# A change to a kernel

A Trainium2 kernel in raw Bass. Each change is traced through the code before it is run; then its result is given, and at the end why.

## The inputs

The reference program's inputs, by name, type and shape:

~~~text
x: float32 [50000, 128]
src: int32 [25000]
dst: int32 [25000]
edge_attr_64: float32 [25000, 64]
L0_gnn_W: float32 [256, 128]
L0_gnn_b: float32 [128]
L1_gnn_W_node: float32 [128, 128]
L1_gnn_b_node: float32 [128]
L1_gnn_W_edge: float32 [64, 128]
L1_gnn_b_edge: float32 [128]
L1_gnn_W_att: float32 [384, 1]
L1_gnn_b_att: float32 [1]
L1_gnn_W_m1: float32 [320, 128]
L1_gnn_b_m1: float32 [128]
L1_gnn_W_m2: float32 [128, 128]
L1_gnn_b_m2: float32 [128]
L1_gnn_W_m3: float32 [128, 128]
L1_gnn_b_m3: float32 [128]
~~~

## The kernel

This version passes the check below. Parts that the changes do not touch are left out, as marked.

~~~python
from contextlib import ExitStack
import concourse.bass as bass
from concourse import mybir
F32 = mybir.dt.float32
I32 = mybir.dt.int32
U8 = mybir.dt.uint8
BF16 = mybir.dt.bfloat16
ALU = mybir.AluOpType
ACT = mybir.ActivationFunctionType
AX_X = mybir.AxisListType.X
P = 128
TPG = 4
GE = TPG * P
SLOTS = 4
KW = 252
EPS = 1e-5
SKIP = 1 << 20
LOWEST = -3.0e38
RSQRT_SEED = 0x5F3759DF
class Steps:
    def __init__(self, eng, sem):
        self.eng, self.sem, self.n = eng, sem, 0
    def inc(self, ins):
        ins.then_inc(self.sem, 1)
        self.n += 1
    def wait(self, later=0):
        self.eng.wait_ge(self.sem, self.n - later)
class LoopSteps:
    def __init__(self, eng, sem):
        self.eng, self.sem, self.base, self.n = eng, sem, 0, 0
    def inc(self, ins):
        ins.then_inc(self.sem, 1)
        self.n += 1
    def wait(self, later=0):
        self.eng.wait_ge(self.sem, self.base + (self.n - later))
    def enter(self, i, per_body):
        self.before, self.per_body = self.base + self.n, per_body
        self.base, self.n = self.before + i * per_body, 0
    def leave(self, trips):
        assert self.n == self.per_body, (self.n, self.per_body)
        self.base, self.n = self.before + trips * self.per_body, 0
def over(eng, signal, n, each=1):
    if n < 0:
        return
    if isinstance(signal, list):
        eng.wait_ge(signal[n % SLOTS], each * (n // SLOTS + 1))
    else:
        eng.wait_ge(signal, each * (n + 1))
def in_order(groups, stages):
    first = min(lag for lag, _ in stages)
    for m in range(first, groups + max(lag for lag, _ in stages)):
        for lag, stage in stages:
            if 0 <= m - lag < groups:
                stage(m - lag)
def gnn_kernel(nc, x, edge_attr, W, idx_in, src_pad, dst_pad, eaT_in, wpack, out):
    N, C = x.shape
    E, DE = edge_attr.shape
    TILES = -(-E // GE) * TPG
    G = TILES // TPG
    EP = TILES * P
    KT = -(-EP // KW)
    LAST = G - 1
    TAIL = E - (TILES - 1) * P
    assert C == P and 0 < TAIL <= P and KT <= P and dst_pad.shape[0] == KT * KW + 1
    def mirrored(n):
        return LAST - n
    with ExitStack() as ctx:
        def sb(name, shape, dt=F32):
            return ctx.enter_context(nc.sbuf_tensor(name, shape, dt))
        def sem(name):
            return ctx.enter_context(nc.semaphore(name))
        def ring(name):
            return [sem(f"{name}{u}") for u in range(SLOTS)]
        def all_over(eng, signal, each=1):
            for n in range(G - SLOTS, G) if isinstance(signal, list) else (LAST,):
                over(eng, signal, n, each)
        src_sorted = nc.dram_tensor("src_sorted", [EP, 1], I32).ap()
        dst_sorted = nc.dram_tensor("dst_sorted", [KT * KW + 1, 1], I32).ap()
        edge_attr_sorted = nc.dram_tensor("edge_attr_sorted", [EP, DE], F32).ap()
        eaT_sorted = nc.dram_tensor("eaT_sorted", [DE, EP], F32).ap()
        same_dram = nc.dram_tensor("same_dram", [1, KT * KW + 1], U8).ap()
        table = nc.dram_tensor("table", [2 * EP, C], F32).ap()
        wp = sb("wp", list(wpack.shape))
        ident = sb("ident", [P, P])
        ones = sb("ones", [P, P])
        idx_raw = sb("idx_raw", [P, 3, TILES], I32)
        rows = sb("rows", [KT, 4, KW], I32)
        same_row = sb("same_row", [KT, 2, KW])
        same_u8 = sb("same_u8", [KT, KW], U8)
        zero_u8 = sb("zero_u8", [1, 1], U8)
        key = sb("key", [KT, 2, KW])
        key_parts = sb("key_parts", [KT, 2, KW + 1], BF16)
        key_first = sb("key_first", [KT, 1])
        descents = sb("descents", [P, 1])
        unsorted = sb("unsorted", [1, 1], I32)
        same = sb("same", [P, TILES])
        is_last = sb("is_last", [P, TILES])
        idx_src = sb("idx_src", [P, TILES], I32)
        idx_dst = sb("idx_dst", [P, TILES], I32)
        idx_out = sb("idx_out", [P, TILES], I32)
        idx_y = sb("idx_y", [P, TILES], I32)
        src_key = sb("src_key", [P, TILES])
        own_row = sb("own_row", [P, TILES], I32)
        signs = sb("signs", [P, TILES])
        key_base = sb("key_base", [P, TILES])
        found_i = sb("found_i", [P, TILES], I32)
        found = sb("found", [P, TILES])
        pad_mask = sb("pad_mask", [P, 1])
        own = sb("own", [P, 1])
        counts = sb("counts", [P, 6])
        ranks = sb("ranks", [P, TILES], I32)
        rank_now = sb("rank_now", [P, 1], I32)
        src_now = sb("src_now", [P, 1], I32)
        dst_now = sb("dst_now", [P, 1], I32)
        big = sb("big", [P, EP])
        xs = sb("xs", [P, SLOTS, GE])
        xd = sb("xd", [P, SLOTS, GE])
        aux = sb("aux", [P, SLOTS, GE])
        flags = sb("flags", [P, KT * KW + 1], U8)
        xn = sb("xn", [P, 2, 2 * GE])
        hs = sb("hs", [P, 2, GE])
        hd = sb("hd", [P, 2, GE])
        m_a = sb("m_a", [P, 2, GE])
        run = sb("run", [P, 2, GE])
        compared = sb("compared", [P, TPG, KW], BF16)
        logits = sb("logits", [P, TILES])
        exps = sb("exps", [P, TILES])
        sm = sb("sm", [P, 4])
        mrow = sb("mrow", [1, 2])
        W_Y = 2 * TPG
        W_ALL = 3 * TPG
        bst = sb("bst", [P, 2, W_ALL, 6])
        diff = sb("diff", [P, 2, W_ALL])
        var = sb("var", [P, 2, W_ALL])
        newton = sb("newton", [P, 2, 2, W_ALL])
        mean = sb("mean", [P, 2, 2, W_ALL])
        rstd = sb("rstd", [P, 2, 2, W_ALL])
        y_scale = sb("y_scale", [P, TILES])
        y_shift = sb("y_shift", [P, TILES])
        lower = hs[:, 0, 0:P]
        square = hs[:, 0, P:2 * P]
        below = xn[:, :, :].rearrange("p a b -> p (a b)").bitcast(U8)
        ea_now = hd[:, 0, 0:DE]
        bank = [ctx.enter_context(nc.psum_tensor(f"bank{i}", [P, 512], F32)) for i in range(8)]
        def reach(n):
            u = n % SLOTS
            return m_a[0:KT, u // 2, :].bitcast(BF16)[:, u % 2 * GE:(u % 2 + 1) * GE]
        def weight(name):
            rows_, first, width = W[name]
            return wp[0:rows_, first:first + width]
        s_fill = sem("s_fill")
        s_index = sem("s_index")
        s_weights = sem("s_weights")
        s_ident0 = sem("s_ident0")
        s_ident = sem("s_ident")
        s_ones = sem("s_ones")
        s_const = sem("s_const")
        s_dve = sem("s_dve")
        s_link = sem("s_link")
        s_descents = sem("s_descents")
        s_descents_sum = sem("s_descents_sum")
        s_unsorted = sem("s_unsorted")
        s_idx = sem("s_idx")
        s_same = sem("s_same")
        s_flags_dram = sem("s_flags_dram")
        s_flags = sem("s_flags")
        s_keys = sem("s_keys")
        s_wdiff = sem("s_wdiff")
        s_u = sem("s_u")
        s_u_in = sem("s_u_in")
        s_copy = sem("s_copy")
        s_issue = sem("s_issue")
        s_run0 = sem("s_run0")
        u_dst_in = sem("u_dst_in")
        u_step = sem("u_step")
        u_lower0 = sem("u_lower0")
        u_lower = sem("u_lower")
        u_ranked = sem("u_ranked")
        u_in = sem("u_in")
        u_taken = sem("u_taken")
        u_out = sem("u_out")
        u_pads = sem("u_pads")
        u_turned = sem("u_turned")
        u_index = sem("u_index")
        a_src = ring("a_src")
        a_gathered = ring("a_gathered")
        a_kept = ring("a_kept")
        a_reach = sem("a_reach")
        a_keys = sem("a_keys")
        a_signs = sem("a_signs")
        a_copied = sem("a_copied")
        a_normed = sem("a_normed")
        a_turned = sem("a_turned")
        a_relu = sem("a_relu")
        a_msg = sem("a_msg")
        a_biased = sem("a_biased")
        a_max = sem("a_max")
        a_back = sem("a_back")
        a_y = sem("a_y")
        a_spilled = ring("a_spilled")
        a_links_y = sem("a_links_y")
        normed_y = sem("normed_y")
        s_idx_y = sem("s_idx_y")
        s_ones_row = sem("s_ones_row")
        b_ea = ring("b_ea")
        b_gathered = ring("b_gathered")
        b_normed = sem("b_normed")
        b_turned_y = sem("b_turned_y")
        b_turned = sem("b_turned")
        b_hd = sem("b_hd")
        b_hs = sem("b_hs")
        b_first = sem("b_first")
        b_g1 = sem("b_g1")
        b_turned_g = sem("b_turned_g")
        b_kept_g = sem("b_kept_g")
        b_second = sem("b_second")
        b_g2 = sem("b_g2")
        s_logits = sem("s_logits")
        s_max = sem("s_max")
        s_maxT = sem("s_maxT")
        s_max1 = sem("s_max1")
        s_maxb = sem("s_maxb")
        s_negmax = sem("s_negmax")
        s_exps = sem("s_exps")
        s_sum = sem("s_sum")
        s_inv = sem("s_inv")
        c_wide = sem("c_wide")
        c_y = ring("c_y")
        c_third = sem("c_third")
        c_msg = sem("c_msg")
        c_alpha = sem("c_alpha")
        c_wm = sem("c_wm")
        c_sum = sem("c_sum")
        c_back = sem("c_back")
        c_out = sem("c_out")
        c_scattered = ring("c_scattered")
        def flat(a):
            return a.rearrange("(o n) -> o n", o=1)
        def column(a):
            return a.rearrange("(n o) -> n o", o=1)
        def tile(buf, u, j):
            return buf[:, u, j * P:(j + 1) * P]
        def segment(n):
            return big[:, n * GE:(n + 1) * GE]
        def by_tile(a):
            return a.rearrange("p (j c) -> p j c", c=C)
        def table_rows(first, n):
            return table[first + n * GE:first + (n + 1) * GE, :].rearrange("(p j) c -> p j c", p=P)
        block = ctx.enter_context(nc.Block())
        DST_PIECE = E // 5
        assert E % DST_PIECE == 0
        PIECE = 8 * P
        PIECES = N // PIECE
        assert (N - PIECES * PIECE) % 16 == 0
        LATE = 9
        A_GATHERS = 2 * TPG * 16
        GATHERS = TPG * 16
        QUARTER = EP // 4
        @block.sync
        def _(sp):
            def rows_in(dst, done):
                whole_rows, all_keys = KW * (KT - 1), KW * KT
                sp.dma_start(rows[:, 0, :], dst[0:all_keys].rearrange("(t k) -> t k", k=KW)).then_inc(done, 16)
                sp.dma_start(rows[:, 1, :], dst[1:all_keys + 1].rearrange("(t k) -> t k", k=KW)).then_inc(done, 16)
                sp.dma_start(rows[1:KT, 2, :], dst[0:whole_rows].rearrange("(t k) -> t k", k=KW)).then_inc(done, 16)
                sp.dma_start(rows[1:KT, 3, :], dst[1:whole_rows + 1].rearrange("(t k) -> t k", k=KW)
                             ).then_inc(done, 16)
            sp.dma_start(idx_raw[:, :, :], idx_in).then_inc(s_index, 16)
            sp.wait_ge(s_fill, 2)
            rows_in(dst_pad, s_index)
            def phases(src, eaT):
                sp.wait_ge(s_same, 1)
                sp.dma_start(same_dram[:, 0:1], zero_u8[:, :]).then_inc(s_flags_dram, 16)
                sp.dma_start(same_dram[0, 1:1 + KT * KW].rearrange("(t k) -> t k", k=KW), same_u8[:, :]
                             ).then_inc(s_flags_dram, 16)
                def flags_in(first, end):
                    sp.dma_start(flags[:, first:end], same_dram[:, first:end].broadcast_to([P, end - first])
                                 ).then_inc(s_flags, 16)
                def copy_x(first, rows_):
                    sp.dma_start(out[first:first + rows_, :].rearrange("(a b) c -> a (b c)", a=16),
                                 x[first:first + rows_, :].rearrange("(a b) c -> a (b c)", a=16)
                                 ).then_inc(s_copy, 16)
                def copy_piece(i):
                    if i < PIECES:
                        copy_x(i * PIECE, PIECE)
                    elif i == PIECES:
                        copy_x(PIECES * PIECE, N - PIECES * PIECE)
                def src_a(n):
                    over(sp, a_reach, n - SLOTS)
                    sp.dma_start(aux[0:KT, n % SLOTS, :].bitcast(I32),
                                 src[:, n * GE:(n + 1) * GE].broadcast_to([KT, GE])).then_inc(a_src[n % SLOTS], 16)
                    if n == 0:
                        sp.wait_ge(s_flags_dram, 16 * 2)
                        flags_in(0, SLOTS * GE + 1)
                    if n == SLOTS - 1:
                        flags_in(SLOTS * GE + 1, KT * KW + 1)
                def keep_xs(n):
                    over(sp, a_gathered, n, A_GATHERS)
                    sp.dma_start(table_rows(EP, n), by_tile(xs[:, n % SLOTS, :])).then_inc(a_kept[n % SLOTS], 16)
                def copy_a(n):
                    if n % 2 == 0:
                        copy_piece(n // 2)
                def spill(n):
                    over(sp, a_y, n)
                    over(sp, a_spilled, n - SLOTS, 16)
                    sp.dma_start(table_rows(0, n), by_tile(segment(n))).then_inc(a_spilled[n % SLOTS], 16)
                in_order(G, [(2, keep_xs), (0, src_a), (2, copy_a), (9, spill)])
                def ea_b(n):
                    u = n % SLOTS
                    over(sp, b_first, n - SLOTS, 2)
                    sp.dma_start(aux[0:DE, u, :], eaT[:, mirrored(n) * GE:(mirrored(n) + 1) * GE]
                                 ).then_inc(b_ea[u], 16)
                def copy_b(n):
                    if n % 2 == 0:
                        copy_piece(G // 2 + 1 + n // 2)
                all_over(sp, a_reach)
                in_order(G, [(0, ea_b), (SLOTS, copy_b)])
                def y_c(n):
                    over(sp, c_out, n - SLOTS)
                    sp.dma_start(by_tile(xd[:, n % SLOTS, :]), table_rows(0, n)).then_inc(c_y[n % SLOTS], 16)
                all_over(sp, a_normed)
                all_over(sp, a_copied)
                all_over(sp, a_spilled, 16)
                in_order(G, [(0, y_c)])
            sp.wait_ge(s_unsorted, 1)
            with sp.If(sp.value_load(unsorted[0:1, 0:1], min_val=0, max_val=EP) > 0):
                sp.dma_start(src_sorted[E:EP, :], column(src_pad[E:EP])).then_inc(u_pads, 16)
                sp.dma_start(dst_sorted[E:KT * KW + 1, :], column(dst_pad[E:KT * KW + 1])).then_inc(u_pads, 16)
                sp.dma_start(eaT_sorted[:, E:EP], eaT_in[:, E:EP]).then_inc(u_pads, 16)
                for c in range(0, E, DST_PIECE):
                    sp.dma_start(big[:, c:c + DST_PIECE].bitcast(I32),
                                 flat(dst_pad[c:c + DST_PIECE]).broadcast_to([P, DST_PIECE])).then_inc(u_dst_in, 16)
                sp.wait_ge(u_out, 48 * TILES)
                sp.wait_ge(u_pads, 48)
                def turn(t, n):
                    sp.dma_start(eaT_sorted[:, bass.ds(t * P, n)].rearrange("d p -> p d"),
                                 edge_attr_sorted[bass.ds(t * P, n), :], allow_slow_non_contiguous=True
                                 ).then_inc(u_turned, 16)
                with sp.Fori(0, TILES - 1) as t:
                    turn(t, P)
                turn(TILES - 1, TAIL)
                sp.wait_ge(u_turned, 16 * TILES)
                sp.wait_ge(s_descents, 1)
                rows_in(dst_sorted.rearrange("n o -> (n o)"), u_index)
                src1, dst1 = src_sorted.rearrange("n o -> (n o)"), dst_sorted.rearrange("n o -> (n o)")
                for q, a in ((0, src1[0:EP]), (1, dst1[0:EP]), (2, dst1[1:EP + 1])):
                    sp.dma_start(idx_raw[:, q, :], a.rearrange("(t p) -> p t", p=P), allow_slow_non_contiguous=True
                                 ).then_inc(u_index, 16)
                phases(src_sorted.rearrange("n o -> o n"), eaT_sorted)
            with sp.Else():
                phases(flat(src_pad), eaT_in)
        @block.gpsimd
        def _(pool):
            last_row = pool.to_reg(N - 1)
            pool.memset(rows[0:1, 2, :], -1).then_inc(s_fill, 1)
            pool.memset(rows[0:1, 3, :], -2).then_inc(s_fill, 1)
            pool.memset(ident[:, :], 0.0)
            pool.memset(pad_mask[:, :], 0.0).then_inc(s_ident0, 1)
            pool.wait_ge(s_ident0, 1)
            pool.affine_select(out=ident[:, :], in_=ident[:, :], compare_op=ALU.not_equal, fill=1.0, base=0,
                               pattern=[[-1, P]], channel_multiplier=1).then_inc(s_ident, 1)
            pool.affine_select(out=pad_mask[:, :], in_=pad_mask[:, :], compare_op=ALU.is_gt, fill=LOWEST / 4,
                               base=TAIL, pattern=[[0, 1]], channel_multiplier=-1).then_inc(s_const, 1)
            pool.iota(own_row[:, :], pattern=[[P, TILES]], base=EP, channel_multiplier=1).then_inc(s_const, 1)
            def issue():
                pool.sem_inc(s_issue, 1)
            def gather(n, m, buf, index, source, done):
                u = n % SLOTS
                for j in range(TPG):
                    c = m * TPG + j
                    pool.indirect_dma_start(tile(buf, u, j), None, source,
                                            bass.IndirectOffsetOnAxis(ap=index[:, c:c + 1], axis=0)
                                            ).then_inc(done[u], 16)
            last_edge = pool.to_reg(E - 1)
            pool.wait_ge(s_unsorted, 1)
            with pool.If(pool.value_load(unsorted[0:1, 0:1], min_val=0, max_val=EP) > 0):
                pool.memset(lower, 1.0).then_inc(u_lower0, 1)
                pool.wait_ge(u_lower0, 1)
                pool.affine_select(out=lower, in_=lower, compare_op=ALU.is_gt, fill=0.0, base=0,
                                   pattern=[[-1, P]], channel_multiplier=1).then_inc(u_lower, 1)
                pool.wait_ge(u_ranked, 1)
                def place(t, n):
                    pool.dma_start(ea_now[0:n, :], edge_attr[bass.ds(t * P, n), :]).then_inc(u_in, 16)
                    pool.dma_start(src_now[0:n, :], column(src_pad[bass.ds(t * P, n)])).then_inc(u_in, 16)
                    pool.dma_start(dst_now[0:n, :], column(dst_pad[bass.ds(t * P, n)])).then_inc(u_in, 16)
                    pool.tensor_copy(rank_now[:, :], ranks[:, bass.ds(t, 1)]).then_inc(u_taken, 1)
                    pool.wait_ge(u_taken, t + 1)
                    pool.wait_ge(u_in, t * 48 + 48)
                    issue()
                    for buf, dram in ((ea_now, edge_attr_sorted), (src_now[:, :], src_sorted),
                                      (dst_now[:, :], dst_sorted)):
                        pool.indirect_dma_start(dram, bass.IndirectOffsetOnAxis(ap=rank_now[:, 0:1], axis=0), buf,
                                                None, bounds_check=last_edge, oob_is_err=False
                                                ).then_inc(u_out, 16)
                    pool.wait_ge(u_out, t * 48 + 48)
                    issue()
                with pool.Fori(0, TILES - 1) as t:
                    place(t, P)
                place(TILES - 1, TAIL)
            def gather_a(n):
                over(pool, a_normed, n - SLOTS)
                over(pool, a_copied, n - SLOTS)
                over(pool, a_kept, n - SLOTS, 16)
                issue()
                gather(n, n, xs, idx_src, x, a_gathered)
                gather(n, n, xd, idx_dst, x, a_gathered)
            pool.wait_ge(s_idx, 1)
            in_order(G, [(0, gather_a)])
            all_over(pool, a_normed)
            all_over(pool, a_kept, 16)
            all_over(pool, a_spilled, 16)
            pool.wait_ge(s_idx_y, 1)
            def gather_b(n):
                over(pool, b_normed, n - SLOTS)
                issue()
                gather(n, mirrored(n), xs, idx_y, table, b_gathered)
            in_order(G, [(0, gather_b)])
            pool.wait_ge(s_copy, 16 * (PIECES + 1))
            def scatter_c(n):
                u = n % SLOTS
                over(pool, c_out, n)
                issue()
                for j in range(TPG):
                    c = n * TPG + j
                    pool.indirect_dma_start(out, bass.IndirectOffsetOnAxis(ap=idx_out[:, c:c + 1], axis=0),
                                            tile(aux, u, j), None, bounds_check=last_row, oob_is_err=False
                                            ).then_inc(c_scattered[u], 16)
# ... lines 428 to 430 left out
        def _(dve):
# ... lines 432 to 436 left out
            dve.memset(key_parts[:, 1, KW:KW + 1], float(KW))
            dve.memset(run[:, 1, GE - 1:GE], 0.0).then_inc(s_run0, 1)
            dve.wait_ge(s_run0, 1)
            dve.memset(key_parts[0:1, 1, KW:KW + 1], 0.0).then_inc(s_run0, 1)
            def gather_indices():
                dve.tensor_scalar(idx_src[:, :], idx_raw[:, 0, :], 0.0, float(N - 1), ALU.max, ALU.min)
                dve.tensor_scalar(idx_dst[:, :], idx_raw[:, 1, :], 0.0, float(N - 1), ALU.max, ALU.min)
# ... lines 444 to 490 left out
            st.inc(dve.tensor_tensor(same_row[:, 1, :], rows[:, 2, :], rows[:, 3, :], ALU.is_equal))
            st.wait()
            dve.tensor_copy(same_u8[:, :], same_row[:, 0, :]).then_inc(s_same, 1)
            for q in range(2):
                ins = dve.scalar_tensor_tensor(out=key[:, q, :], in0=rows[:, 2 * q, :], scalar=2.0,
                                               in1=same_row[:, q, :], op0=ALU.mult, op1=ALU.subtract)
            st.inc(ins)
            st.wait()
            st.inc(dve.tensor_tensor(key[:, 0, :], key[:, 0, :], key[:, 1, :], ALU.subtract))
            st.wait()
            st.inc(dve.tensor_scalar(rows[:, 0, :], key[:, 0, :], 256.0, None, ALU.add))
            st.wait()
            st.inc(dve.tensor_scalar(rows[:, 0, :], rows[:, 0, :], 511, None, ALU.bitwise_and))
            st.wait()
            st.inc(dve.tensor_scalar(key[:, 1, :], rows[:, 0, :], -256.0, None, ALU.add))
            st.wait()
            dve.tensor_copy(key_parts[:, 1, 0:KW], key[:, 1, :])
            dve.tensor_tensor(key_parts[:, 0, 0:KW], key[:, 0, :], key[:, 1, :], ALU.subtract)
            dve.wait_ge(s_run0, 2)
            st.inc(dve.tensor_tensor(same[:, :], idx_raw[:, 1, :], idx_raw[:, 2, :], ALU.is_equal))
            st.wait()
            dve.scalar_tensor_tensor(out=idx_out[:, :], in0=same[:, :], scalar=float(SKIP),
                                     in1=idx_raw[:, 1, :], op0=ALU.mult, op1=ALU.add).then_inc(s_keys, 1)
            dve.wait_ge(s_weights, 16)
            dve.tensor_tensor(weight("w0_dst"), weight("w0_dst"), weight("w0_src"), ALU.subtract
                              ).then_inc(s_wdiff, 1)
            dve.wait_ge(s_u, 1)
            dve.tensor_copy(weight("w1_src")[:, P:P + 1], bank[6][:, 0:1])
            dve.tensor_copy(weight("w1_dst")[:, P:P + 1], bank[6][:, 1:2])
            dve.tensor_copy(weight("w1_edge")[:, P:P + 1], bank[6][0:DE + 1, 2:3]).then_inc(s_u_in, 1)
            def stats(n, first, tiles):
                for j, t in enumerate(tiles):
                    ins = dve.bn_stats(bst[:, n % 2, first + j, :], t)
                st.inc(ins)
            def norm_links(pair, c0, c1):
                e = bst[:, :, c0:c1, :]
                m0, m1, q0, q1 = e[:, :, :, 1], e[:, :, :, 4], e[:, :, :, 2], e[:, :, :, 5]
                d, v, mu, y = (diff[:, :, c0:c1], var[:, :, c0:c1], mean[:, pair, :, c0:c1], rstd[:, pair, :, c0:c1])
                t, w = newton[:, 0, :, c0:c1], newton[:, 1, :, c0:c1]
                def stt(o, i, s, j, op0, op1):
                    return dve.scalar_tensor_tensor(out=o, in0=i, scalar=s, in1=j, op0=op0, op1=op1)
                st.wait()
                dve.tensor_tensor(d, m0, m1, ALU.subtract)
                st.inc(stt(v, q0, P * EPS, q1, ALU.add, ALU.add))
                yield
                st.wait()
                stt(mu, d, 0.5, m1, ALU.mult, ALU.add)
                st.inc(stt(t, d, 0.25, d, ALU.mult, ALU.mult))
                yield
                st.wait()
                st.inc(stt(v, v, 1.0 / P, t, ALU.mult, ALU.add))
                yield
                st.wait()
                st.inc(dve.tensor_scalar(y.bitcast(I32), v.bitcast(I32), -0.5, float(RSQRT_SEED), ALU.mult, ALU.add))
                yield
                st.wait()
                dve.tensor_scalar(w, y, 0.375, None, ALU.mult)
                st.inc(dve.tensor_tensor(t, y, y, ALU.mult))
                yield
                st.wait()
                st.inc(dve.tensor_tensor(t, t, v, ALU.mult))
                yield
                st.wait()
                st.inc(stt(t, t, -10.0 / 3, t, ALU.add, ALU.mult))
                yield
                st.wait()
                st.inc(stt(y, t, 5.0, w, ALU.add, ALU.mult))
                yield
                st.wait()
                st.inc(stt(t, y, -0.5, y, ALU.mult, ALU.mult))
                yield
                st.wait()
                st.inc(dve.tensor_tensor(t, t, v, ALU.mult))
                yield
                st.wait()
                st.inc(stt(y, t, 1.5, y, ALU.add, ALU.mult))
                yield
            def applies(n, tiles, turned, normed):
                pair, k = n // 2 % 2, n % 2
                over(dve, turned, n - 2)
                for j, t in enumerate(tiles):
                    ins = dve.tensor_scalar(tile(xn, k, j), t, mean[:, pair, k, j:j + 1], rstd[:, pair, k, j:j + 1],
                                            ALU.subtract, ALU.mult)
                ins.then_inc(normed, 1)
            def tiles_a(n):
                return [tile(buf, n % SLOTS, j) for buf in (xs, xd) for j in range(TPG)]
            def tiles_b(n):
                return [tile(xs, n % SLOTS, j) for j in range(TPG)]
            def links_y(n):
                lo, hi = max(n - 1, 0), min(n, LAST)
                pair, q0, q1 = (n + 6) // 2 % 2, lo % 2, hi % 2 + 1
                part = slice(lo * TPG, (hi + 1) * TPG)
                scale = y_scale[:, part].rearrange("p (g j) -> p g j", j=TPG)
                st.wait()
                st.inc(dve.tensor_tensor(scale, rstd[:, pair, q0:q1, W_Y:W_ALL],
                                         is_last[:, part].rearrange("p (g j) -> p g j", j=TPG), ALU.mult))
                yield
                st.wait()
                dve.scalar_tensor_tensor(out=y_shift[:, part].rearrange("p (g j) -> p g j", j=TPG),
                                         in0=mean[:, pair, q0:q1, W_Y:W_ALL], scalar=-1.0, in1=scale,
                                         op0=ALU.mult, op1=ALU.mult).then_inc(a_links_y, 1)
                yield
            def reach_a(n):
                over(dve, a_src, n, 16)
                over(dve, a_keys, n - SLOTS, 2)
                dve.tensor_scalar(reach(n), aux[0:KT, n % SLOTS, :].bitcast(I32), key_first[:, 0:1], None, ALU.is_ge
                                  ).then_inc(a_reach, 1)
            def max_a(n):
                d = n % 2
                over(dve, a_biased, n)
                over(dve, a_back, n - 2)
                over(dve, a_max, n - 1)
                if n == 0:
                    dve.wait_ge(s_flags, 16)
                if n == SLOTS:
                    dve.wait_ge(s_flags, 32)
                dve.tensor_tensor_scan(run[:, d, :], flags[:, n * GE:(n + 1) * GE], bank[4][:, :],
                                       run[:, 1 - d, GE - 1:GE], ALU.mult, ALU.max).then_inc(a_max, 1)
            def add_y(n):
                over(dve, a_back, n)
                over(dve, a_copied, n)
                dve.tensor_tensor(segment(n), bank[6][:, :], segment(n), ALU.add).then_inc(a_y, 1)
            def stats_y(n):
                over(dve, a_y, n)
                stats(n, W_Y, [big[:, n * GE + j * P:n * GE + (j + 1) * P] for j in range(TPG)])
            def chain_a(n, with_y):
                yield from norm_links(n // 2 % 2, 0, W_ALL if with_y else W_Y)
                if with_y:
                    yield from links_y(n - 6)
            def chain_y(n):
                stats_y(n - 1)
                if n < G:
                    stats_y(n)
                for _ in norm_links((n + 6) // 2 % 2, W_Y, W_ALL):
                    pass
                for _ in links_y(n):
                    pass
            def find_rows():
                dve.wait_ge(a_signs, 2 * G)
                dve.wait_ge(s_const, 2)
                st.inc(dve.tensor_scalar(found_i[:, :], signs[:, :], float(KW), None, ALU.add))
                st.wait()
                st.inc(dve.tensor_scalar(found_i[:, :], found_i[:, :], 1, None, ALU.bitwise_and))
                dve.tensor_scalar(signs[:, :], signs[:, :], float(KW), None, ALU.add)
                st.wait()
                st.inc(dve.tensor_copy(found[:, :], found_i[:, :]))
                st.wait()
                st.inc(dve.tensor_tensor(signs[:, :], signs[:, :], found[:, :], ALU.subtract))
                st.wait()
                st.inc(dve.scalar_tensor_tensor(out=signs[:, :], in0=signs[:, :], scalar=0.5, in1=key_base[:, :],
                                                op0=ALU.mult, op1=ALU.add))
                st.wait()
                st.inc(dve.tensor_tensor(signs[:, :], signs[:, :], own_row[:, :], ALU.subtract))
                st.wait()
                st.inc(dve.tensor_tensor(signs[:, :], signs[:, :], found[:, :], ALU.mult))
                st.wait()
                st.inc(dve.tensor_tensor(found_i[:, :], signs[:, :], own_row[:, :], ALU.add))
                st.wait()
                dve.tensor_scalar(idx_src[:, :], found_i[:, :], P - 1, 2, ALU.bitwise_and, ALU.logical_shift_left)
                dve.tensor_scalar(idx_dst[:, :], found_i[:, :], 7, TPG - 1, ALU.logical_shift_right, ALU.bitwise_and)
                st.inc(dve.tensor_scalar(found_i[:, :], found_i[:, :], 9, 9, ALU.logical_shift_right,
                                         ALU.logical_shift_left))
                st.wait()
                st.inc(dve.tensor_tensor(idx_dst[:, :], idx_dst[:, :], idx_src[:, :], ALU.bitwise_or))
                st.wait()
                dve.tensor_tensor(idx_y[:, :], found_i[:, :], idx_dst[:, :], ALU.bitwise_or).then_inc(s_idx_y, 1)
                dve.memset(aux[DE:DE + 1, :, :], 1.0).then_inc(s_ones_row, 1)
            dve.wait_ge(s_run0, 2)
            reach_a(0)
            for n in range(0, G):
                if n >= 2:
                    st.wait()
                    applies(n - 2, tiles_a(n - 2), a_turned, a_normed)
                if n >= 6:
                    stats_y(n - 6)
                if n + 1 < G:
                    reach_a(n + 1)
                over(dve, a_gathered, n, A_GATHERS)
                stats(n, 0, tiles_a(n))
                chain = chain_a(n, n % 2 and n >= 7) if n % 2 or n == LAST else iter(())
                next(chain, None)
                if n >= 4:
                    max_a(n - 4)
                next(chain, None)
                next(chain, None)
                if n >= 5:
                    add_y(n - 5)
                for _ in chain:
                    pass
            st.wait()
            applies(LAST - 1, tiles_a(LAST - 1), a_turned, a_normed)
            applies(LAST, tiles_a(LAST), a_turned, a_normed)
            max_a(LAST - 3)
            add_y(LAST - 4)
            chain_y(LAST - 5)
            max_a(LAST - 2)
            add_y(LAST - 3)
            find_rows()
            max_a(LAST - 1)
            add_y(LAST - 2)
            chain_y(LAST - 3)
            max_a(LAST)
            add_y(LAST - 1)
            add_y(LAST)
            chain_y(LAST - 1)
            chain_y(LAST + 1)
            all_over(dve, a_msg)
            dve.memset(hd[:, 1, 0:1], 0.0).then_inc(s_run0, 1)
            dve.wait_ge(s_run0, 3)
            def spread_b(n):
                d, m = n % 2, mirrored(n)
                over(dve, b_turned_y, n)
                over(dve, b_first, n - 2, 2)
                over(dve, b_hd, n - 1)
                dve.tensor_tensor_scan(hd[:, d, ::-1], flags[:, m * GE + 1:(m + 1) * GE + 1][:, ::-1],
                                       bank[2 + d][:, ::-1], hd[:, 1 - d, 0:1], ALU.mult, ALU.max
                                       ).then_inc(b_hd, 1)
            for n in range(0, G + 2):
                if 0 <= n - 2 < G:
                    st.wait()
                    applies(n - 2, tiles_b(n - 2), b_turned, b_normed)
                    spread_b(n - 2)
                if n < G:
                    over(dve, b_gathered, n, GATHERS)
                    stats(n, 0, tiles_b(n))
                chain = norm_links(n // 2 % 2, 0, TPG) if n % 2 and n - 1 < G else iter(())
                for _ in chain:
                    pass
            over(dve, b_g1, 0, 2)
            pads = logits[:, TILES - 1:TILES]
            dve.tensor_tensor(pads, pads, pad_mask[:, :], ALU.add).then_inc(s_logits, 1)
            dve.wait_ge(s_logits, 1)
            over(dve, b_g1, LAST, 2)
            dve.tensor_reduce(sm[:, 0:1], logits[:, :], AX_X, ALU.max).then_inc(s_max, 1)
            dve.wait_ge(s_maxT, 1)
            dve.tensor_reduce(mrow[:, 0:1], bank[0][0:1, 0:P], AX_X, ALU.max).then_inc(s_max1, 1)
            dve.wait_ge(s_maxb, 1)
            dve.tensor_scalar(sm[:, 1:2], bank[1][:, 0:1], -1.0, None, ALU.mult).then_inc(s_negmax, 1)
            dve.memset(run[:, 1, GE - 1:GE], 0.0).then_inc(s_run0, 1)
            dve.wait_ge(s_run0, 4)
            def weigh(n):
                d = n % 2
                over(dve, c_alpha, n)
                over(dve, c_msg, n)
                over(dve, c_sum, n - 2)
                dve.tensor_tensor(bank[6 + d][:, :], m_a[:, d, :], bank[d][:, :], ALU.mult).then_inc(c_wm, 1)
            def sum_c(n):
                d = n % 2
                over(dve, c_wm, n)
                over(dve, c_back, n - 2)
                over(dve, c_sum, n - 1)
                dve.tensor_tensor_scan(run[:, d, :], flags[:, n * GE:(n + 1) * GE], bank[6 + d][:, :],
                                       run[:, 1 - d, GE - 1:GE], ALU.mult, ALU.add).then_inc(c_sum, 1)
            def add_out(n):
                u, d = n % SLOTS, n % 2
                over(dve, c_back, n)
                over(dve, c_y, n, 16)
                over(dve, c_scattered, n - SLOTS, GATHERS)
                dve.scalar_tensor_tensor(out=aux[:, u, :], in0=bank[4 + d][:, :], scalar=sm[:, 3:4],
                                         in1=xd[:, u, :], op0=ALU.mult, op1=ALU.add).then_inc(c_out, 1)
            dve.wait_ge(s_sum, 1)
            dve.reciprocal(sm[:, 3:4], bank[6][:, 0:1]).then_inc(s_inv, 1)
            dve.wait_ge(s_inv, 1)
            in_order(G, [(0, weigh), (1, sum_c), (3, add_out)])
        @block.tensor
        def _(pe):
            def turn(dest, source):
                for j in range(TPG):
                    ins = pe.transpose(dest[:, j * P:(j + 1) * P], source(j), ident[:, :])
                return ins
            pe.wait_ge(s_ones, 1)
            pe.wait_ge(s_descents, 1)
            pe.matmul(bank[6][0:1, 0:1], descents[:, :], ones[:, 0:1], start=True, stop=True
                      ).then_inc(s_descents_sum, 1)
            pe.wait_ge(s_unsorted, 1)
            pe.wait_ge(s_weights, 16)
            watt = weight("watt")
            pe.matmul(bank[6][:, 0:1], weight("wnT"), watt[:, 0:1], start=True, stop=True)
            pe.matmul(bank[6][:, 1:2], weight("wnT"), watt[:, 1:2], start=True, stop=True)
            for k, (lhs, rhs) in enumerate(((weight("weT"), watt[:, 2:3]), (weight("bnode_last"), watt[:, 0:1]),
                                            (weight("bnode_last"), watt[:, 1:2]),
                                            (weight("one_last"), weight("batt")))):
                ins = pe.matmul(bank[6][0:DE + 1, 2:3], lhs, rhs, start=k == 0, stop=k == 3)
            ins.then_inc(s_u, 1)
            pe.wait_ge(s_u_in, 1)
            pe.wait_ge(s_wdiff, 1)
            pe.wait_ge(s_ident, 1)
            pe.wait_ge(s_keys, 1)
            def keys_a(n, h):
                over(pe, a_reach, n)
                over(pe, a_signs, 2 * n + h - 2)
                dest = bank[7] if h else bank[5]
                for q in range(2):
                    j = 2 * h + q
                    for part in range(2):
                        ins = pe.matmul(dest[:, q * (KW + 1):(q + 1) * (KW + 1)], reach(n)[:, j * P:(j + 1) * P],
                                        key_parts[:, part, :], start=part == 0, stop=part == 1)
                ins.then_inc(a_keys, 1)
            def turn_a(n):
                d = n % 2
                over(pe, a_normed, n)
                over(pe, a_relu, n - 2)
                turn(bank[d], lambda j: tile(xn, d, j))
                turn(bank[2 + d], lambda j: tile(xn, d, TPG + j)).then_inc(a_turned, 1)
            def messages_a(n):
                d = n % 2
                over(pe, a_relu, n)
                over(pe, a_max, n - 1)
                pe.matmul(bank[4][:, :], weight("w0_src"), hs[:, d, :], start=True, stop=False)
                pe.matmul(bank[4][:, :], weight("w0_dst"), hd[:, d, :], start=False, stop=True).then_inc(a_msg, 1)
            def back_a(n):
                d = n % 2
                over(pe, a_max, n)
                over(pe, a_y, n - 1)
                turn(bank[6], lambda j: tile(run, d, j)).then_inc(a_back, 1)
            in_order(G, [(1, turn_a), (0, lambda n: keys_a(n, 0)), (2, messages_a), (0, lambda n: keys_a(n, 1)),
                         (3, back_a)])
            def turn_y_b(n):
                d, m = n % 2, mirrored(n)
                if n < LATE:
                    pe.wait_ge(normed_y, G - LATE + n + 1)
                over(pe, b_hd, n - 2)
                turn(bank[2 + d], lambda j: big[:, m * GE + j * P:m * GE + (j + 1) * P]).then_inc(b_turned_y, 1)
            def turn_b(n):
                d = n % 2
                over(pe, b_normed, n)
                over(pe, b_hs, n - 2)
                turn(bank[d], lambda j: tile(xn, d, j)).then_inc(b_turned, 1)
# ... lines 819 to 832 left out
            def turn_g_b(n):
                over(pe, b_g1, n, 2)
                over(pe, b_kept_g, n - 1)
                turn(bank[7], lambda j: tile(m_a, n % 2, j)).then_inc(b_turned_g, 1)
            def second_b(n):
                over(pe, b_kept_g, n)
                over(pe, b_g2, n - 1)
                pe.matmul(bank[6][:, :], weight("w2"), run[:, n % 2, :], start=True, stop=True).then_inc(b_second, 1)
# ... lines 841 to 850 left out
            def third_c(n):
                over(pe, c_msg, n - 2)
                pe.matmul(bank[2 + n % 2][:, :], weight("w3"), segment(n), start=True, stop=True).then_inc(c_third, 1)
            def third_ahead(n):
                if n + 2 < G:
                    third_c(n + 2)
            def spread_c(n):
                d = n % 2
                over(pe, c_wide, n)
                over(pe, c_wm, n - 2)
                turn(bank[d], lambda j: tile(xn, d, j)).then_inc(c_alpha, 1)
            def total():
                pe.wait_ge(s_exps, 1)
                pe.matmul(bank[6][:, 0:1], ones[:, :], sm[:, 2:3], start=True, stop=True).then_inc(s_sum, 1)
            def back_c(n):
                d = n % 2
                over(pe, c_sum, n)
                over(pe, c_out, n - 2)
                turn(bank[4 + d], lambda j: tile(run, d, j)).then_inc(c_back, 1)
# ... lines 870 to 874 left out
        def _(act):
            act.dma_start(wp[:, :], wpack).then_inc(s_weights, 16)
            def copy_a(n):
                over(act, a_gathered, n, A_GATHERS)
                act.activation(segment(n), xd[:, n % SLOTS, :], ACT.Copy).then_inc(a_copied, 1)
            def signs_a(n, h):
                over(act, a_keys, 2 * n + h)
                over(act, a_signs, 2 * n + h - 2)
                dest = bank[7] if h else bank[5]
                keys = dest[:, 0:2 * (KW + 1)].rearrange("p (q k) -> p q k", k=KW + 1)
                t = n * TPG + 2 * h
                for q in range(2):
                    act.activation(compared[:, 2 * h + q, :], keys[:, q, 0:KW], ACT.Sign, bias=src_key[:, t + q:t + q + 1],
                                   scale=-1.0, accum_out=signs[:, t + q:t + q + 1])
                act.activation(key_base[:, t:t + 2], keys[:, :, KW], ACT.Copy).then_inc(a_signs, 1)
            def relu_a(n):
                d = n % 2
                over(act, a_turned, n)
                over(act, a_msg, n - 2)
                act.activation(hs[:, d, :], bank[d][:, :], ACT.Relu)
                act.activation(hd[:, d, :], bank[2 + d][:, :], ACT.Relu).then_inc(a_relu, 1)
            def bias_a(n):
                over(act, a_msg, n)
                act.activation(bank[4][:, :], bank[4][:, :], ACT.Identity, bias=weight("b0")).then_inc(a_biased, 1)
            def norm_y(m):
                for j in range(TPG):
                    c = m * TPG + j
                    rows_y = big[:, c * P:(c + 1) * P]
                    ins = act.activation(rows_y, rows_y, ACT.Identity, scale=y_scale[:, c:c + 1],
                                         bias=y_shift[:, c:c + 1])
                ins.then_inc(normed_y, 1)
            def norm_y_a(n):
                if n < G - LATE:
                    act.wait_ge(a_links_y, n // 2 + 1)
                    over(act, a_spilled, n, 16)
                    norm_y(n)
# ... lines 911 to 915 left out
            def relu_b(n):
                d = n % 2
                over(act, b_turned, n)
                over(act, b_first, n - 2, 2)
                act.activation(hs[:, d, :], bank[d][:, :], ACT.Relu).then_inc(b_hs, 1)
            def norm_y_b(n):
                if n < LATE:
                    m = mirrored(n)
                    act.wait_ge(a_links_y, m // 2 + 1)
                    over(act, a_spilled, m, 16)
                    norm_y(m)
            def gelu1_b(n, h):
                d, t = n % 2, mirrored(n) * TPG + 2 * h
                half = bank[4 + h][:, 0:2 * (P + 1)].rearrange("p (q c) -> p q c", c=P + 1)
                over(act, b_first, 2 * n + h)
                over(act, b_turned_g, n - 2)
                act.activation(m_a[:, d, h * 2 * P:(h + 1) * 2 * P].rearrange("p (q c) -> p q c", c=P),
                               half[:, :, 0:P], ACT.Gelu_apprx_tanh)
                act.activation(logits[:, t:t + 2], half[:, :, P], ACT.Copy).then_inc(b_g1, 1)
            def keep_g_b(n):
                over(act, b_turned_g, n)
                over(act, b_second, n - 2)
                act.activation(run[:, n % 2, :], bank[7][:, :], ACT.Copy).then_inc(b_kept_g, 1)
            def gelu2_b(n):
                over(act, b_second, n)
                act.activation(segment(mirrored(n)), bank[6][:, :], ACT.Gelu_apprx_tanh, bias=weight("b_m2")
                               ).then_inc(b_g2, 1)
# ... lines 943 to 946 left out
            def message_c(n):
                d = n % 2
                over(act, c_third, n)
                over(act, c_wm, n - 2)
                act.activation(m_a[:, d, :], bank[2 + d][:, :], ACT.Identity, bias=weight("b_m3")).then_inc(c_msg, 1)
            def message_ahead(n):
                if n + 2 < G:
                    message_c(n + 2)
# ... lines 955 to 960 left out
            def wide_c(n):
                d = n % 2
                over(act, c_alpha, n - 2)
                act.activation(xn[:, d, 0:GE].rearrange("p (j c) -> p j c", c=P),
                               exps[:, n * TPG:(n + 1) * TPG].rearrange("p (j c) -> p j c", c=1)
                               .broadcast_to([P, TPG, P]), ACT.Copy).then_inc(c_wide, 1)
            in_order(G, [(0, wide_c), (0, message_ahead)])
def kernel(**inputs):
# ... lines 969 to 972 left out
    def given(name):
        return _np.ascontiguousarray(inputs[name])
    x, src, dst, ea = given("x"), given("src"), given("dst"), given("edge_attr_64")
    n, e, de, c = x.shape[0], src.shape[0], ea.shape[1], x.shape[1]
    tiles = -(-e // GE) * TPG
    ep = tiles * P
    keys = -(-ep // KW) * KW
# ... lines 980 to 995 left out
    def with_spare(a):
        return _np.pad(a, ((0, 0), (0, 1)))
    parts = [("w0_dst", w0[:c]), ("w0_src", w0[c:]), ("w1_src", with_spare(w1[:c])),
# ... lines 999 to 1002 left out
             ("batt", given("L1_gnn_b_att").reshape(1, 1))]
    places, first = {}, 0
    for name, a in parts:
        places[name] = (a.shape[0], first, a.shape[1])
        first += a.shape[1]
    wpack = _np.zeros((P, first), _np.float32)
    for name, a in parts:
        rows, at, width = places[name]
# ... lines 1011 to 1013 left out
    for name, a in (("x", x), ("edge_attr_64", ea), ("idx", idx_in), ("src", src_pad), ("dst", dst_pad),
# ... lines 1015 to 1017 left out
        args.append(nc.dram_tensor(f"in_{name}_dram", a.shape, _mybir.dt.from_np(a.dtype), kind="ExternalInput").ap())
    out = nc.dram_tensor("out_0_dram", x.shape, _mybir.dt.float32, kind="ExternalOutput").ap()
# ... lines 1020 to 1023 left out
~~~

## The check

Each version is built for the chip and then run in the instruction-level simulator with its race detector on. The run must end, and the outputs must be finite and agree with the reference within bounds. A version can fail by a data race, a semaphore race, a deadlock, NaN or inf, wrong values, a read of memory that it has not written, or a refusal by the build. The simulator fills memory that was never written with NaN and refuses most reads of bytes that still belong to an earlier tile.

## Change 1, to the kernel above

~~~diff
--- before.py
+++ after.py
@@ -164,6 +164,7 @@
         s_same = sem("s_same")
         s_flags_dram = sem("s_flags_dram")
         s_flags = sem("s_flags")
+        s_flags_rest = sem("s_flags_rest")
         s_keys = sem("s_keys")
         s_wdiff = sem("s_wdiff")
         s_u = sem("s_u")
@@ -273,9 +274,9 @@
                 sp.dma_start(same_dram[:, 0:1], zero_u8[:, :]).then_inc(s_flags_dram, 16)
                 sp.dma_start(same_dram[0, 1:1 + KT * KW].rearrange("(t k) -> t k", k=KW), same_u8[:, :]
                              ).then_inc(s_flags_dram, 16)
-                def flags_in(first, end):
+                def flags_in(first, end, done):
                     sp.dma_start(flags[:, first:end], same_dram[:, first:end].broadcast_to([P, end - first])
-                                 ).then_inc(s_flags, 16)
+                                 ).then_inc(done, 16)
                 def copy_x(first, rows_):
                     sp.dma_start(out[first:first + rows_, :].rearrange("(a b) c -> a (b c)", a=16),
                                  x[first:first + rows_, :].rearrange("(a b) c -> a (b c)", a=16)
@@ -291,9 +292,9 @@
                                  src[:, n * GE:(n + 1) * GE].broadcast_to([KT, GE])).then_inc(a_src[n % SLOTS], 16)
                     if n == 0:
                         sp.wait_ge(s_flags_dram, 16 * 2)
-                        flags_in(0, SLOTS * GE + 1)
+                        flags_in(0, SLOTS * GE + 1, s_flags)
                     if n == SLOTS - 1:
-                        flags_in(SLOTS * GE + 1, KT * KW + 1)
+                        flags_in(SLOTS * GE + 1, KT * KW + 1, s_flags_rest)
                 def keep_xs(n):
                     over(sp, a_gathered, n, A_GATHERS)
                     sp.dma_start(table_rows(EP, n), by_tile(xs[:, n % SLOTS, :])).then_inc(a_kept[n % SLOTS], 16)
@@ -603,7 +604,7 @@
                 if n == 0:
                     dve.wait_ge(s_flags, 16)
                 if n == SLOTS:
-                    dve.wait_ge(s_flags, 32)
+                    dve.wait_ge(s_flags_rest, 16)
                 dve.tensor_tensor_scan(run[:, d, :], flags[:, n * GE:(n + 1) * GE], bank[4][:, :],
                                        run[:, 1 - d, GE - 1:GE], ALU.mult, ALU.max).then_inc(a_max, 1)
             def add_y(n):
@@ -669,21 +670,19 @@
                 stats(n, 0, tiles_a(n))
                 chain = chain_a(n, n % 2 and n >= 7) if n % 2 or n == LAST else iter(())
                 next(chain, None)
-                if n >= 4:
-                    max_a(n - 4)
+                if n >= 3:
+                    max_a(n - 3)
                 next(chain, None)
                 next(chain, None)
-                if n >= 5:
-                    add_y(n - 5)
+                if n >= 4:
+                    add_y(n - 4)
                 for _ in chain:
                     pass
             st.wait()
             applies(LAST - 1, tiles_a(LAST - 1), a_turned, a_normed)
             applies(LAST, tiles_a(LAST), a_turned, a_normed)
-            max_a(LAST - 3)
-            add_y(LAST - 4)
+            max_a(LAST - 2)
             chain_y(LAST - 5)
-            max_a(LAST - 2)
             add_y(LAST - 3)
             find_rows()
             max_a(LAST - 1)
~~~

### Trace

1. Hunks in order.
   - Semaphore list: one new scalar name, `s_flags_rest`.
   - `flags_in` takes a third argument `done` and increments it by 16.
   - `src_a`: the DMA at n == 0 signals `s_flags`, and the one at n == SLOTS - 1 signals `s_flags_rest`. The `flags` ranges are unchanged.
   - `max_a`: at n == SLOTS it waits `s_flags_rest` ≥ 16 instead of `s_flags` ≥ 32.
   - DVE loop: `max_a(n - 4)` becomes `max_a(n - 3)` from n = 3, and `add_y(n - 5)` becomes `add_y(n - 4)` from n = 4. Touched: `run`, bank[4], bank[6], `big` segments, `a_max`, `a_y`.
   - Epilogue: `max_a(LAST - 3)` and `add_y(LAST - 4)` go, and `max_a(LAST - 2)` moves ahead of `chain_y(LAST - 5)`.

2. Is there a semaphore free for the new name? The printed names count as follows: 23 of the first s_ group, 11 of u_, 32 of a_ and its neighbours up to `s_ones_row`, 19 of b_, 9 from `s_logits` to `s_inv`, and 16 of c_. That is 110, now 111. The Trainium skill's overview gives 256 per NeuronCore. Room is ample.

3. Does every wait on the flags now mean the right bytes? `flags_in(0, SLOTS * GE + 1, s_flags)` writes columns 0..2048. Groups 0..3 read `flags[:, n * GE:(n + 1) * GE]`, at most column 2047, after `s_flags` ≥ 16. Group 4 reads 2048..2559, of which 2049 onward belongs to the second DMA, and `max_a(4)` waits `s_flags_rest` ≥ 16. Each semaphore now has exactly one DMA, and the DMA page says only the full 16 means that all data landed. Two DMAs sharing a count could have filled 16 between them; that ambiguity is removed. Both calls sit inside `phases`, which runs in exactly one of the If/Else arms, so neither count doubles. The later readers `spread_b` and `sum_c` are DVE work after `max_a(4)`, so they are behind both waits.

4. Can the second DMA be late enough to block? It is issued at SP step 3, after `keep_xs(1)`, which needs the gathers of group 1, and those have no earlier-group waits. `max_a(4)` now runs at DVE iteration 7, so SP needs nothing from it.

5. First trips on DVE. At n = 3: `applies(1)`, `reach_a(4)`, stats, one chain step, then `max_a(0)`. It waits `a_biased` ≥ 1, hence `messages_a(0)`. PE step m runs `turn_a(m-1)`, `keys_a(m,0)`, `messages_a(m-2)`, `keys_a(m,1)`, `back_a(m-3)`, so `messages_a(0)` is in step 2 behind `turn_a(1)`. That needs `a_normed(1)`, which `applies(1)` at the top of this same iteration supplies. `keys_a(2,0)` needs reach 2, made at iteration 1. PE therefore gets there.
   At n = 4: `max_a(1)`, then `add_y(0)` waits `a_back` ≥ 1, in PE step 3. That step needs `a_normed(2)` (top of iteration 4), reach 3 (iteration 2), `a_max(0)` (iteration 3), and signs (2,1) through `a_signs`. All DVE inputs are earlier in DVE order.

6. General trip n. `max_a(n-3)` waits `a_back(n-5)`, in PE step n-2. That one waits `a_max(n-5)` (iteration n-2) and `a_y(n-6)` (`add_y` at iteration n-2). `messages_a(n-3)`, in step n-1, waits `a_max(n-4)` (iteration n-1) and sits behind `turn_a(n-2)`, whose `a_normed(n-2)` is at the top of iteration n. `add_y(n-4)` needs `back_a(n-4)` in the same step n-1, which waits `a_max(n-4)` and `a_y(n-5)`. The slack against PE is small but positive: nothing needed comes from PE step n, which would need `a_normed(n-1)` from iteration n+1.

7. ACT order. `bias_a(n-3)` must not stand behind an ACT stage that needs PE step n. The `in_order` call of ACT for this phase is among the left-out lines. If `bias_a` has lag 2, matching `messages_a`, it lies in ACT step n-1, where `relu_a(n-2)` and `signs_a(n-1, ...)` need only PE step n-1: open. With lag 3 behind a lag-0 `signs_a` it would stall. The printed lines do not show such an order, and no fault can be rested on it.

8. Could `norm_y_a` on ACT close a cycle? It needs `a_links_y` for its pair, made at DVE iteration k+7 for even k or k+6 for odd k, after `max_a` of that iteration. The earlier `max_a` takes one iteration of slack. The limit `n < G - LATE` with LATE = 9 and SP's spill lag of 9 suit a late stage, but its own lag is left out. `a_spilled(k)` needs SP step k+9, which asks for gathers k+7 and reach k+5; those depend on `a_normed(k+3)` at most, iteration k+5. Only the unseen lag remains.

9. Epilogue. Iteration LAST now does `max_a(LAST-3)` and `add_y(LAST-4)`, so the two removed calls are not lost. The sequence continues `max_a(LAST-2)`, `add_y(LAST-3)`, `max_a(LAST-1)`, `add_y(LAST-2)`, `max_a(LAST)`, `add_y(LAST-1)`, `add_y(LAST)`: each group once, in order, so the `a_max` and `a_y` counts stay G.
   `max_a(LAST-2)` needs PE step LAST, hence `a_normed(LAST-1)`, supplied by the `applies` just before. It now precedes `chain_y(LAST-5)`; would ACT need that chain's links first? `norm_y_a` stops at LAST-9, whose links come at iteration LAST-3 if LAST is even (the pairing of the `chain_y` calls, ending with LAST alone, says even). No.
   `chain_y(LAST-5)` reads segments LAST-6 and LAST-5 under `a_y`; the latter was added at iteration LAST-1.

10. Are the moved accesses ordered in memory? `run[:, d, :]` is rewritten only after `a_back(n-2)`, and the carry is read after `a_max(n-1)`. Bank[4] passes PE → ACT → DVE through `a_msg` and `a_biased`, and returns to PE by `over(pe, a_max, n - 1)`. Bank[6] is read after `a_back(n)`, and rewritten after `over(pe, a_y, n - 1)`. `add_y` reads and writes `segment(n)` after `a_copied(n)`; spill and `stats_y` wait `a_y`. These are explicit waits on completed instructions, so moving the calls earlier leaves no pair loose.

11. Does moving them between chain steps disturb the `st` counts? Neither `max_a` nor `add_y` calls `st.inc`, and each chain step begins with its own `st.wait()`. For even n, the `next(chain, None)` calls return at once. In the epilogue, `st.wait()` before the applies still stands, which separates the repeated `stats_y(LAST-6)` writes to `bst`.

12. Weighing. Values are unchanged: the same scans run over the same flags in the same group order. The riskiest access is the scan at n = 3 on bank[4], closed by `over(dve, a_biased, n)` and fed through `a_normed(n-2)` at the top of the iteration. The residual risk is a deadlock through the unseen ACT order. A pass is forecast.

Verdict before the run: it passes the check (chance of passing: 77 in 100).

### Result

The version passed the check. It also gave the right result on a Trainium2 chip.

## Why change 1 passed

A near version failed with a semaphore race:

~~~text
SemaphoreRace: DVE (I-3945) waits for semaphore $115 s_flags >= 16, which can be met by SP (I-697) (incremented it to 16) and also by SP (I-706) (incremented it to 32): on hardware the wait may pass after either.
~~~

From that version to this one:

~~~diff
--- before.py
+++ after.py
@@ -165,4 +165,5 @@
         s_flags_dram = sem("s_flags_dram")
         s_flags = sem("s_flags")
+        s_flags_rest = sem("s_flags_rest")
         s_keys = sem("s_keys")
         s_wdiff = sem("s_wdiff")
@@ -274,7 +275,7 @@
                 sp.dma_start(same_dram[0, 1:1 + KT * KW].rearrange("(t k) -> t k", k=KW), same_u8[:, :]
                              ).then_inc(s_flags_dram, 16)
-                def flags_in(first, end):
+                def flags_in(first, end, done):
                     sp.dma_start(flags[:, first:end], same_dram[:, first:end].broadcast_to([P, end - first])
-                                 ).then_inc(s_flags, 16)
+                                 ).then_inc(done, 16)
                 def copy_x(first, rows_):
                     sp.dma_start(out[first:first + rows_, :].rearrange("(a b) c -> a (b c)", a=16),
@@ -292,7 +293,7 @@
                     if n == 0:
                         sp.wait_ge(s_flags_dram, 16 * 2)
-                        flags_in(0, SLOTS * GE + 1)
+                        flags_in(0, SLOTS * GE + 1, s_flags)
                     if n == SLOTS - 1:
-                        flags_in(SLOTS * GE + 1, KT * KW + 1)
+                        flags_in(SLOTS * GE + 1, KT * KW + 1, s_flags_rest)
                 def keep_xs(n):
                     over(sp, a_gathered, n, A_GATHERS)
@@ -604,5 +605,5 @@
                     dve.wait_ge(s_flags, 16)
                 if n == SLOTS:
-                    dve.wait_ge(s_flags, 32)
+                    dve.wait_ge(s_flags_rest, 16)
                 dve.tensor_tensor_scan(run[:, d, :], flags[:, n * GE:(n + 1) * GE], bank[4][:, :],
                                        run[:, 1 - d, GE - 1:GE], ALU.mult, ALU.max).then_inc(a_max, 1)
~~~

The easiest place to break is the first flags wait. `max_a(0)` needs columns 0 to 511 of `flags`, and the move to `max_a(n - 3)` makes it wait at DVE iteration 3 instead of 4. In the near version both `flags_in` DMAs add 16 to `s_flags`. The message says that the wait for `s_flags >= 16` can be met by I-697, which takes it to 16, or by I-706, which takes it to 32. These are likely the DMAs of `src_a(0)` and `src_a(SLOTS - 1)`.

The rule comes from the message, and the DMA page agrees: partial increments of two DMAs in flight can fill one count. Here `flags_in(0, SLOTS * GE + 1, s_flags)` is the only increment of `s_flags`, and `dve.wait_ge(s_flags_rest, 16)` has its own DMA.

The shared semaphore also stood in the passing kernel. What likely protected it there: at iteration 4, `over(dve, a_gathered, n, A_GATHERS)` precedes `max_a(0)`. Gather 4 waits `over(pool, a_kept, n - SLOTS, 16)`, so `keep_xs(0)` is done, and SP issued it after the first flags DMA. A strongly ordered increment lands after earlier writes of that SDMA engine. The gather awaited at iteration 3 has no such wait behind it. `reach_a(4)` there does wait for `src_a(4)`, which SP issues after the flags DMAs, but that DMA covers only KT partitions and may use fewer than 16 engines, so it need not prove the first flags DMA done.

The trace in hindsight. The forecast was right. Step 3 decided it: one DMA per semaphore, since two "could have filled 16 between them". It did not say that the earlier `max_a` is what exposes the shared count, and step 12 ranked bank[4] as the riskiest access instead.

Step 11 is false in "For even n, the `next(chain, None)` calls return at once": at n == LAST, which step 9 finds even, `chain` is `chain_a(LAST, False)`, so they run real steps. The conclusion about `st` stands.

Steps 7 and 8 rested on the left-out ACT order. The result settles those doubts: no deadlock in the simulator run, and a right result on the chip.

To carry over. When a wait on a semaphore fed by two DMAs is moved earlier, check which preceding waits had already proved the first DMA done; if the move passes them, each DMA needs its own semaphore, unless the wait is for the total of both DMAs (as `sp.wait_ge(s_flags_dram, 16 * 2)` is), another wait before it still proves the first DMA done, or the second DMA's increment is ordered after the wait or after the first DMA's increment.
